# A change to a kernel

A Trainium2 kernel in Tile for eight cores. Each change is traced through the code before it is run; then its result is given, and at the end why.

## The inputs

From the reference program:

~~~python
kernel_name = 'mk_adaln_d1_jaxref_r8_2bd802'
~~~

The reference program's inputs, by name, type and shape, before any split over the cores:

~~~text
L0_attn_x: bfloat16 [8, 512, 128]
L0_attn_Wqkv: bfloat16 [384, 128]
L0_attn_bqkv: bfloat16 [384]
L0_attn_Wout: bfloat16 [128, 128]
L0_attn_bout: bfloat16 [128]
L0_attn_gamma: bfloat16 [128]
L0_attn_beta: bfloat16 [128]
L0_ffn_ln1_w: bfloat16 [128]
L0_ffn_ln1_b: bfloat16 [128]
L0_ffn_w_qkv: bfloat16 [128, 384]
L0_ffn_w_proj: bfloat16 [128, 128]
L0_ffn_ln2_w: bfloat16 [128]
L0_ffn_ln2_b: bfloat16 [128]
L0_ffn_gate_w: bfloat16 [128, 8]
L0_ffn_gate_b: bfloat16 [8]
L0_ffn_w1: bfloat16 [8, 128, 512]
L0_ffn_w2: bfloat16 [8, 512, 128]
L0_c: bfloat16 [8, 128]
L0_wmod: bfloat16 [128, 768]
~~~

## The kernel

This version passes the check below. Parts that the changes do not touch are left out, as marked.

~~~python
# ... lines 1 to 3 stand in the diff
from concourse import mybir
F32 = mybir.dt.float32
BF = mybir.dt.bfloat16
FH = mybir.dt.float16
U32 = mybir.dt.uint32
A = mybir.AluOpType
AF = mybir.ActivationFunctionType
PSUM = bass.MemoryType.PSUM
P = 128
NT = 4
# ... lines 14 to 25 stand in the diff
    def __getitem__(self, k):
        return self.t[k]
class Sched:
    JOINT = ("exp", "tanh")
    OUT = {"pe": 0.2, "act": 0.19, "dve": 0.14, "pool": 0.09}
    def __init__(self, pools):
# ... lines 32 to 43 stand in the diff
                pred.update(lastw.get(k, ()))
                readers.setdefault(k, []).append(o["i"])
            for k in o["w"]:
                if k in self.JOINT:
                    lastw.setdefault(k, []).append(o["i"])
                else:
                    pred.update(lastw.get(k, ()))
                    pred.update(readers.get(k, ()))
# ... lines 52 to 135 stand in the diff
def _consts():
    ident = np.eye(P, dtype=np.float32)
    causal = np.triu(np.ones((64, 64), np.float32))
    causal = np.concatenate([causal, causal], axis=0)
    m16 = (np.arange(P)[:, None] // HE == np.arange(H)[None, :]).astype(np.float32)
    hm = np.repeat(m16.reshape(P, 4, 4).sum(1), P, axis=1)
    bd = np.repeat(m16, HE + 1, axis=1)
    code = np.concatenate([ident * (e + 1) - 1 for e in range(NE)], axis=1)
    iota8 = np.tile(np.arange(NE, dtype=np.float32), (P, 1))
# ... lines 145 to 150 stand in the diff
    e2[0, :, HE] = hi
    e2[1, :, HE] = eps - np.float32(hi)
# ... lines 153 to 159 stand in the diff
    I = {k[3:]: v for k, v in ins.items()}
    x, c = I["attn_x"], I["c"]
    tabs = [nc.inline_tensor(t, name=n) for t, n in zip(_consts(), ("t_id", "t_sel", "t_mask", "t_code"))]
    from contextlib import ExitStack
    with ExitStack() as st:
        cp = st.enter_context(tc.tile_pool(name="cp", bufs=1))
        wk = st.enter_context(tc.tile_pool(name="wk", bufs=NT))
        sp = st.enter_context(tc.tile_pool(name="sp", bufs=1, space=PSUM))
        mp = st.enter_context(tc.tile_pool(name="mp", bufs=1, space=PSUM))
        sch = Sched({"m": (mp, 4), "s": (sp, 2)})
        op, ptile = sch.op, sch.ptile
        def load(shape, dt, name, src, eng=nc.sync):
            t = cp.tile(shape, dt, name=name)
            eng.dma_start(out=t[:], in_=src)
            return t
        def row(v, r=1):
            return v[:].rearrange("(r d) -> r d", r=r)
# ... lines 177 to 182 stand in the diff
        ccol = load([P, 1], BF, "ccol", col(c[0]), nc.scalar)
        wmod = load([P, 6 * P], BF, "wmod", I["wmod"][:], nc.scalar)
# ... lines 185 to 194 stand in the diff
        nc.sync.dma_start(out=lncol[:, 0:1], in_=col(I["ffn_ln1_w"]))
        nc.sync.dma_start(out=lncol[:, 1:2], in_=col(I["ffn_ln1_b"]))
        w2qkv = load([P, 3 * P], BF, "w2qkv", I["ffn_w_qkv"][:])
        wproj = load([P, P], BF, "wproj", I["ffn_w_proj"][:])
        nc.sync.dma_start(out=vecb[0:1, :], in_=row(I["ffn_ln2_w"]))
        nc.sync.dma_start(out=vecb[1:2, :], in_=row(I["ffn_ln2_b"]))
        nc.sync.dma_start(out=vecb[2:3, 0:NE], in_=row(I["ffn_gate_b"]))
        gw = load([P, NE], BF, "gw", I["ffn_gate_w"][:])
        codes = load([P, NE + NE * P], FH, "codes", tabs[3][:])
        w1 = load([P, NE, 512], BF, "w1", I["ffn_w1"].rearrange("e d h -> d e h"))
# ... lines 205 to 218 stand in the diff
        bd = masks[:, 576:576 + 144]
        iota8 = codes[:, 0:NE]
        code = codes[:, NE:NE + NE * P]
        nhalf = cp.tile([P, 4], F32, name="nhalf")
        nc.gpsimd.memset(nhalf[:], -0.5)
        V, G, S, T = nc.vector, nc.gpsimd, nc.scalar, nc.tensor
        th = cp.tile([P, 1], F32, name="th")
        sc = cp.tile([P, 1], FH, name="sc")
        wT = cp.tile([P, 3, P], BF, name="wT")
        mods = cp.tile([P, 2], F32, name="mods")
        scb = cp.tile([P, P], FH, name="scb")
        lncf = cp.tile([P, 2], F32, name="lncf")
        mb = cp.tile([P, 4, P], F32, name="mb")
        gg = cp.tile([P, 2, P], F32, name="gg")
# ... lines 233 to 236 left out
        xb = cp.tile([P, NT, P], F32, name="xb")
# ... lines 238 to 240 left out
        wo2 = cp.tile([P, 2, P], FH, name="wo2")
# ... lines 242 to 244 left out
        bo2 = cp.tile([1, 2, P], FH, name="bo2")
        def setup():
            op("act", 0.1, lambda: S.activation(th[:], ccol[:], AF.Tanh, scale=0.5), ["ccol"], ["th"])
            op("dve", 0.07, lambda: V.scalar_tensor_tensor(out=sc[:], in0=th[:], scalar=1.0, in1=ccol[:], op0=A.add, op1=A.mult), ["th", "ccol"], ["sc"])
            wp = ptile("m", [P, 3, P])
            def f():
                for j in range(3):
                    T.matmul(wp[:, j, :], wq_n[:, j, :], ident, start=(j == 0), stop=(j == 2))
            op("pe", 0.6, f, ["wq_n", "ident"], [wp])
            op("act", 0.37, lambda: S.copy(wT[:], wp[:]), [wp], ["wT"])
            mo_ = ptile("m", [P, 2])
            def f():
                for j in range(2):
                    T.matmul(mo_[:, j:j + 1], wmod[:, j * P:(j + 1) * P], sc[:], start=(j == 0), stop=(j == 1))
            op("pe", 0.2, f, ["wmod", "sc"], [mo_])
            def f():
                V.tensor_scalar(out=mods[:, 0:1], in0=mo_[:, 0:1], scalar1=0.5, scalar2=None, op0=A.mult)
                V.tensor_scalar(out=mods[:, 1:2], in0=mo_[:, 1:2], scalar1=0.5, scalar2=1.0, op0=A.mult, op1=A.add)
            op("dve", 0.13, f, [mo_], ["mods"])
            op("pool", 0.23, lambda: G.tensor_copy(out=scb[:], in_=sc[:, 0:1].to_broadcast([P, P])), ["sc"], ["scb"])
            mbp = ptile("m", [P, 4, P])
            op("pe", 0.53, lambda: T.matmul(mbp[:], scb[:], wmod[:, 2 * P:6 * P], start=True, stop=True), ["scb", "wmod"], [mbp])
            op("act", 0.48, lambda: S.activation(mb[:], mbp[:], AF.Copy, scale=0.5), [mbp], ["mb"])
            def clamp(k, src):
                nm = f"g{k}"
                op("pool", 0.3, lambda: G.tensor_scalar(out=sg[:, k, :], in0=src, scalar1=0.0, scalar2=2.0, op0=A.is_ge, op1=A.mult), ["mb"], ["s" + nm])
                op("pool", 0.26, lambda: G.tensor_scalar(out=sg[:, k, :], in0=sg[:, k, :], scalar1=-1.0, scalar2=1.0, op0=A.add, op1=A.mult), ["s" + nm], ["s" + nm])
                op("pool", 0.4, lambda: G.tensor_tensor(out=gg[:, k, :], in0=sg[:, k, :], in1=src, op=A.mult), ["s" + nm, "mb"], [nm])
                op("pool", 0.26, lambda: G.tensor_scalar(out=gg[:, k, :], in0=gg[:, k, :], scalar1=0.25, scalar2=None, op0=A.max), [nm], [nm])
                op("pool", 0.4, lambda: G.tensor_tensor(out=gg[:, k, :], in0=sg[:, k, :], in1=gg[:, k, :], op=A.mult), ["s" + nm, nm], [nm])
            clamp(0, mb[:, 0, :])
# ... lines 276 to 283 stand in the diff
            op("pe", 0.22, lambda: T.matmul(wop[:], wo_n[:], ident, start=True, stop=True), ["wo_n", "ident"], [wop])
            def f():
                V.tensor_reduce(out=wsum[:, 0:1], in_=wop[:], axis=mybir.AxisListType.X, op=A.add)
                V.tensor_reduce(out=bsum[:, 0:1], in_=va[0:1, 2, :], axis=mybir.AxisListType.X, op=A.add)
                V.tensor_scalar(out=wsum[:, 1:2], in0=wsum[:, 0:1], scalar1=1.0 / P, scalar2=None, op0=A.mult)
                V.tensor_scalar(out=bsum[:, 1:2], in0=bsum[:, 0:1], scalar1=1.0 / P, scalar2=None, op0=A.mult)
                V.tensor_scalar(out=wof[:], in0=wop[:], scalar1=wsum[:, 1:2], scalar2=None, op0=A.subtract)
                V.tensor_scalar(out=bof[:], in0=va[0:1, 2, :], scalar1=bsum[:, 1:2], scalar2=None, op0=A.subtract)
            op("dve", 1.05, f, [wop, "va"], ["wof"])
            op("pool", 0.23, lambda: G.tensor_copy(out=wo2[:, 0, :], in_=wof[:]), ["wof"], ["wo2"])
            op("pool", 0.41, lambda: G.tensor_tensor(out=wo2[:, 1, :], in0=wof[:], in1=gam[:], op=A.mult), ["wof", "gam"], ["wo2"])
            op("pool", 0.23, lambda: G.tensor_copy(out=bo2[:, 0, :], in_=bof[:]), ["wof"], ["wo2"])
            op("pool", 0.41, lambda: G.tensor_tensor(out=bo2[:, 1, :], in0=bof[:], in1=gam[0:1, :], op=A.mult), ["wof", "gam"], ["wo2"])
            op("pool", 0.41, lambda: G.tensor_tensor(out=gbe[:], in0=gg[:, 0, :], in1=va[:, 1, :], op=A.mult), ["g0", "va"], ["gbe"])
            for i in range(NT):
                op("pool", 0.38, lambda i=i: G.tensor_tensor(out=xb[:, i, :], in0=xt[:, i, :], in1=gbe[:], op=A.add), ["xt", "gbe"], [f"xb{i}"])
                if i == 0:
                    op("pool", 0.26, lambda: G.tensor_scalar(out=cb1[:], in0=mb[:, 2, :], scalar1=1.0, scalar2=1.0, op0=A.add, op1=A.mult), ["mb"], ["cb1"])
                    op("pool", 0.13, lambda: G.tensor_copy(out=lncf[:], in_=lncol[:]), ["lncol"], ["lncf"])
            vbp = ptile("m", [P, 2, P])
            def f():
                for k, r in enumerate(("ln2w", "ln2b")):
                    T.matmul(vbp[:, k, :], sel(r), vecb[:], start=(k == 0), stop=(k == 1))
            op("pe", 0.4, f, ["vecb", "sel"], [vbp])
            op("act", 0.27, lambda: S.copy(vb[:], vbp[:]), [vbp], ["vb"])
            clamp(1, mb[:, 3, :])
        def rstd(tag, src_keys, stat, scale=None, eps=1e-5):
            ve = wk.tile([P, 1], F32, name="ve" + tag)
            rs = wk.tile([P, 1], F32, name="rs" + tag)
            if scale is None:
                op("pool", 0.175, lambda: G.tensor_scalar(out=ve[:], in0=stat, scalar1=eps, scalar2=None, op0=A.add), src_keys, [ve.name])
            else:
                op("pool", 0.175, lambda: G.tensor_scalar(out=ve[:], in0=stat, scalar1=scale, scalar2=eps, op0=A.mult, op1=A.add), src_keys, [ve.name])
            op("pool", 0.505, lambda: G.tensor_tensor(out=rs[:], in0=ve[:], in1=nhalf[:, 0:1], op=A.pow), [ve.name], [rs.name])
            return rs[:], rs.name
        def ln_stats(tag, keys, src):
            s6 = wk.tile([P, 6], F32, name="s6" + tag)
            mv = wk.tile([P, 2], F32, name="mv" + tag)
            op("dve", 0.2, lambda: V.bn_stats(out=s6[:], in_=src()), keys, [s6.name])
            op("dve", 0.075, lambda: V.bn_aggr(out=mv[:], in_=s6[:]), [s6.name], [mv.name])
            rs, rk = rstd(tag, [mv.name], mv[:, 1:2])
            return mv[:, 0:1], mv.name, rs, rk
        hT = cp.tile([P, NT, P], FH, name="hT")
        qk = cp.tile([P, NT, 2, P], FH, name="qk")
        vones = cp.tile([P, NT, H, 9], FH, name="vones")
        nc.gpsimd.memset(vones[:, :, :, 8:9], 1.0)
        v2 = cp.tile([P, NT, H, 9], FH, name="v2")
        nc.gpsimd.memset(v2[:, :, :, 8:9], 1.0)
        ktok = cp.tile([P, NT, P], FH, name="ktok")
        x1 = cp.tile([P, NT, P], F32, name="x1")
        h2h = cp.tile([P, NT, P], FH, name="h2h")
        q2 = cp.tile([P, NT, P], FH, name="q2")
        k2m = cp.tile([P, NT, 4, P], FH, name="k2m")
        kr = cp.tile([P, 2], F32, name="kr")
# ... lines 338 to 344 stand in the diff
            mu, mk, rs, rk = ln_stats("x", ["xt"], lambda: xt[:, i, :])
# ... lines 346 to 374 stand in the diff
                sps = ptile("s", [P, 2, 8, 64])
                def f(half=half, sps=sps):
                    for s in range(2):
                        for j in range(4):
                            for g2 in range(2):
# ... lines 380 to 386 stand in the diff
            ss = [1] if i == 0 else [0, 1]
            kv = ptile("m", [P, 2, 144])
            def f():
# ... lines 390 to 396 stand in the diff
            av = ptile("m", [P, H, 9])
            for half in range(2):
                def f(half=half):
                    avf = av[:].rearrange("p h f -> p (h f)")
                    if half == 0:
                        T.matmul(avf, ones2, epsr, start=True, stop=False)
                        for s in ss:
                            T.matmul(avf[64 * s:64 * s + 64], qk[:, i, 0, 64 * s:64 * s + 64], kvs[:, s, :], start=False, stop=False)
                    for s in range(2):
# ... lines 406 to 425 stand in the diff
            rs1, rk1 = rstd("o", ["ssq" + n], ssq[:], scale=1.0 / P)
            op("dve", 0.263, lambda: V.scalar_tensor_tensor(out=x1[:, i, :], in0=ops_[:, 1, :], scalar=rs1, in1=xb[:, i, :], op0=A.mult, op1=A.add), [ops_, rk1, "xb" + n], ["x1" + n])
            mu2, mk2, rs2, rk2 = ln_stats("1", ["x1" + n], lambda: x1[:, i, :])
            t2 = wk.tile([P, P], F32, name="t2")
            op("dve", 0.263, lambda: V.scalar_tensor_tensor(out=t2[:], in0=x1[:, i, :], scalar=mu2, in1=cb1[:], op0=A.subtract, op1=A.mult), ["x1" + n, mk2, "cb1"], ["t2" + n])
            op("dve", 0.263, lambda: V.scalar_tensor_tensor(out=h2h[:, i, :], in0=t2[:], scalar=rs2, in1=mb[:, 1, :], op0=A.mult, op1=A.add), ["t2" + n, rk2, "mb"], ["h2h" + n])
            mu3, mk3, rs3, rk3 = ln_stats("2", ["h2h" + n], lambda: h2h[:, i, :])
            hh = wk.tile([P, P], FH, name="hh")
# ... lines 434 to 447 stand in the diff
                op("dve", 0.07, lambda: V.tensor_scalar(out=kr[:, 0:1], in0=ksum[:], scalar1=1.0 / P, scalar2=None, op0=A.mult), ["ksum"], ["kr"])
            kc = wk.tile([P, P], FH, name="kc")
            op("dve", 0.258, lambda: V.tensor_scalar(out=kc[:], in0=qp[:, 1, :], scalar1=kr[:, 0:1], scalar2=None, op0=A.subtract), [qp, "kr"], ["kc" + n])
            op("act", 0.158, lambda: S.copy(q2[:, i, :], qp[:, 0, :]), [qp], ["q2" + n])
            op("dve", 0.335, lambda: V.tensor_tensor(out=k2m[:, i], in0=kc[:, None, :].to_broadcast([P, 4, P]), in1=hmd, op=A.mult), ["kc" + n, "masks"], ["k2m" + n])
            op("act", 0.158, lambda: S.copy(v2[:, i, :, 0:8], qp[:, 2, :].rearrange("p (h f) -> p h f", h=H)), [qp], ["v2" + n])
        def block(kt, qt):
            sch.tile = qt
            for half in range(2):
                sps = ptile("s", [P, 2, 4, P])
                def f(half=half, sps=sps):
                    for j in range(4):
# ... lines 460 to 466 stand in the diff
        def stage_b(i, cc):
            sch.tile = i
            n = str(i)
            native = i >= 1
            acc = ptile("m", [P, H, 9])
            for part in (range(3), range(3, 4)):
                def f(part=part):
# ... lines 474 to 493 stand in the diff
            xn = wk.tile([P, P], FH, name="xn")
# ... lines 495 to 507 stand in the diff
            dg = wk.tile([P, NE, P], FH, name="dg")
            xm = wk.tile([P, NE, P], FH, name="xm")
            op("dve", 0.13, lambda: V.max(out=mx[:], in_=lg[:]), [lg], ["mx" + n])
            op("dve", 0.13, lambda: V.max_index(out=ix[:], in_max=mx[:], in_values=lg[:]), [lg, "mx" + n], ["ix" + n])
# ... lines 512 to 518 stand in the diff
                    op("act", 0.478, lambda xmp=xmp: S.copy(xm[:, 4:8, :], xmp[:]), [xmp], [f"xm{n}1"])
            op("dve", 0.07, lambda: V.tensor_scalar(out=oh[:], in0=iota8, scalar1=ix[:, 0:1], scalar2=1.0 if native else 0.5, op0=A.is_equal, op1=A.mult), ["ix" + n, "codes"], ["oh" + n])
            hp = ptile("m", [P, 4, P])
            def f():
# ... lines 523 to 529 stand in the diff
            else:
                sq = wk.tile([P, 4, P], F32, name="sq", bufs=1)
                op("act", 0.478, lambda: S.activation(sq[:], hp[:], AF.Square), [hp], ["sq" + n])
                op("dve", 0.6, lambda: V.scalar_tensor_tensor(out=sq[:], in0=sq[:], scalar=1.0 / 0.044715, in1=hp[:], op0=A.add, op1=A.mult), ["sq" + n, hp], ["sq" + n])
                op("act", 0.52, lambda: S.activation(sq[:], sq[:], AF.Tanh, scale=0.044715 * 0.7978845608028654), ["sq" + n], ["sq" + n, "tanh"])
                op("dve", 0.6, lambda: V.scalar_tensor_tensor(out=g[:], in0=sq[:], scalar=1.0, in1=hp[:], op0=A.add, op1=A.mult), ["sq" + n, hp], ["g" + n])
            ym = wk.tile([P, NE, P], BF, name="ym")
            for hf in range(2):
                yq = ptile("m", [P, 4, P])
# ... lines 539 to 545 stand in the diff
                    op("act", 0.478, lambda yq=yq: S.activation(ym[:, 4:8, :], yq[:], AF.Copy, scale=1.0 if native else 0.5), [yq], [f"ym{n}1"])
            mo = ptile("m", [P, P])
            def f():
                T.matmul(mo[:], aT[:], wproj[:], start=True, stop=False)
# ... lines 550 to 556 stand in the diff
            def f():
                cc.remote_dma_broadcast_einops(every[:, i], fin[:, i, :], remote_sem=cc.sems[i], repeat="R p f -> S p R f")
                cc.wait_inc(cc.sems[i], 16, acquire=[every[:, i]])
                nc.sync.dma_start(out=out[:, i * P:(i + 1) * P, :].rearrange("r p d -> p r d"), in_=every[:, i])
            op("pool", 1.5, f, ["fin" + n], ["out" + n])
        with tc.collective(replica_groups=[list(range(8))], shared_outs=[every[:]], sems=NT) as cc:
            setup()
            for i in range(NT):
                stage_a(i)
            for n in range(NT):
                for kt, qt in [(k, n) for k in range(n + 1)] + [(n, q) for q in range(n)]:
                    block(kt, qt)
            for i in range(NT):
                stage_b(i, cc)
            with tc.manual_schedule():
                sch.run()
~~~

## The check

Each version is built for the chip and then run in the instruction-level simulator with its race detector on. The run must end, and the outputs must be finite and agree with the reference within bounds. A version can fail by a data race, a semaphore race, a deadlock, NaN or inf, wrong values, a read of memory that it has not written, or a refusal by the build. The simulator fills memory that was never written with NaN and refuses most reads of bytes that still belong to an earlier tile. Tile gives a tile its slot at its first write; tiles of one tag take their slots in the order in which the code first writes them, while other ready work may be reordered; a deadlock over slots is found when the kernel is built.

## Change 1, to the kernel above

~~~diff
--- before.py
+++ after.py
@@ -1,3 +1,4 @@
+import random
 import numpy as np
 import concourse.bass as bass
 import concourse.tile as tile
@@ -14,12 +15,14 @@
 H = 16
 HE = 8
 NE = 8
-ROWS_A = ["bq", "bk", "bv", "bout", "gamma", "beta"]
+ROWS_A = ["bq", "bk", "bv", "one", "eps", "eps2"]
 ROWS_B = ["ln2w", "ln2b", "gate_b"]
-RI = {n: i for rows in (ROWS_A, ROWS_B) for i, n in enumerate(rows)}
+ROWS_C = ["bout", "gamma", "beta"]
+RI = {n: i for rows in (ROWS_A, ROWS_B, ROWS_C) for i, n in enumerate(rows)}
 NR = len(ROWS_A)
 SHIFT = 72.0
-TILE_BIAS = 4.0
+TILE_BIAS = 2.0
+TICK, TICK0 = 3.4133, 1.6
 class PTile:
     def __init__(self, pool, shape, dt):
         self.pool, self.shape, self.dt, self.t = pool, shape, dt, None
@@ -32,12 +35,11 @@
         self.pools, self.ops, self.avail, self.tile = pools, [], {}, 0
     def ptile(self, pool, shape, dt=F32):
         return PTile(pool, shape, dt)
-    def op(self, eng, dur, fn, r=(), w=()):
-        self.ops.append(dict(eng=eng, dur=dur, fn=fn, r=list(r), w=list(w), tile=self.tile, i=len(self.ops)))
-    def run(self):
+    def op(self, eng, dur, fn, r=(), w=(), cols=0, fixed=False):
+        self.ops.append(dict(eng=eng, dur=dur, fn=fn, r=list(r), w=list(w), tile=self.tile, i=len(self.ops), cols=cols, fixed=fixed))
+    def prepare(self):
         ops = self.ops
-        lastw, readers = {}, {}
-        users = {}
+        lastw, readers, users = {}, {}, {}
         for o in ops:
             pred = set()
             for k in o["r"]:
@@ -52,84 +54,126 @@
                     lastw[k] = [o["i"]]
                     readers[k] = []
             pred.discard(o["i"])
-            for k in set(x for x in o["r"] + o["w"] if isinstance(x, PTile)):
+            o["ps"] = set(x for x in o["r"] + o["w"] if isinstance(x, PTile))
+            for k in o["ps"]:
                 users.setdefault(k, []).append(o["i"])
+            o["new"] = [k for k in o["w"] if isinstance(k, PTile) and users[k] == [o["i"]]]
             o["pred"] = pred
             o["t0"] = max([self.avail.get(k, 0.0) for k in o["r"] if isinstance(k, str)] + [0.0])
-        succ = [[] for _ in ops]
+        self.users = users
+        self.succ = [[] for _ in ops]
         for o in ops:
             for p in o["pred"]:
-                succ[p].append(o["i"])
-        cpl = [0.0] * len(ops)
+                self.succ[p].append((o["i"], self.OUT[ops[p]["eng"]] if ops[p]["eng"] != o["eng"] or o["eng"] == "dve" else 0.0))
+        self.cpl = [0.0] * len(ops)
         for o in reversed(ops):
             i = o["i"]
-            cpl[i] = o["dur"] + max([cpl[j] + self.OUT[o["eng"]] for j in succ[i]] + [0.0])
-        prio = [cpl[o["i"]] - TILE_BIAS * o["tile"] for o in ops]
+            self.cpl[i] = o["dur"] + max([self.cpl[j] + lat for j, lat in self.succ[i]] + [0.0])
+    def plan(self, extra=None):
+        ops = self.ops
+        prio = [self.cpl[o["i"]] - TILE_BIAS * o["tile"] for o in ops]
+        if extra:
+            prio = [p + e for p, e in zip(prio, extra)]
         npred = [len(o["pred"]) for o in ops]
-        fin = [None] * len(ops)
-        ready = {o["i"]: o["t0"] for o in ops if not o["pred"]}
-        free = dict.fromkeys(("pe", "act", "dve", "pool"), 0.0)
+        rt = [o["t0"] for o in ops]
+        ready = {e: [] for e in ("pe", "act", "dve", "pool")}
+        for o in ops:
+            if not o["pred"]:
+                ready[o["eng"]].append(o["i"])
+        free = dict.fromkeys(ready, 0.0)
         slots = {p: [0.0] * n for p, (_, n) in self.pools.items()}
-        where = {}
-        left = {k: len(v) for k, v in users.items()}
-        order = []
-        def slot(o):
-            t = 0.0
-            for k in o["w"]:
-                if isinstance(k, PTile) and k not in where:
-                    av = [x for x in slots[k.pool] if x is not None]
-                    if not av:
-                        return None
-                    t = max(t, min(av))
-            return t
+        where, start, order = {}, [0.0] * len(ops), []
+        left = {k: len(v) for k, v in self.users.items()}
+        ticks = {}
+        end = 0.0
         while len(order) < len(ops):
             best = None
-            for e in free:
+            for e, lst in ready.items():
                 cand = []
-                for i, t in ready.items():
-                    if ops[i]["eng"] == e:
-                        s = slot(ops[i])
-                        if s is not None:
-                            cand.append((max(t, s), i))
+                for i in lst:
+                    t = rt[i]
+                    for k in ops[i]["new"]:
+                        av = [x for x in slots[k.pool] if x is not None]
+                        t = max(t, min(av)) if av else None
+                        if t is None:
+                            break
+                    if t is not None:
+                        cand.append((t, i))
                 if not cand:
                     continue
                 te = max(free[e], min(cand)[0])
-                pick = max((prio[i], -i) for t, i in cand if t <= te + 0.02)
-                i = -pick[1]
-                key = (te, -pick[0], i)
+                p, i = max((prio[i], -i) for t, i in cand if t <= te + 0.02)
+                key = (te, -p, -i)
                 if best is None or key < best:
                     best = key
             if best is None:
-                raise RuntimeError(str([(k.pool, k.shape, [(ops[u]['eng'], ops[u]['r'], ops[u]['tile'], npred[u], u in ready) for u in users[k] if fin[u] is None]) for k in where if left[k]] + [ops[i]['w'] for i in ready]))
+                return 1e9, None, None, None
             te, _, i = best
             o = ops[i]
-            for k in o["w"]:
-                if isinstance(k, PTile) and k not in where:
-                    av = [(x, n) for n, x in enumerate(slots[k.pool]) if x is not None]
-                    where[k] = min(av)[1]
-                    slots[k.pool][where[k]] = None
-            o["start"] = te
-            end = te + o["dur"]
-            free[o["eng"]] = end
-            fin[i] = end
-            del ready[i]
+            for k in o["new"]:
+                where[k] = min((x, n) for n, x in enumerate(slots[k.pool]) if x is not None)[1]
+                slots[k.pool][where[k]] = None
+            dur = o["dur"]
+            if o["eng"] == "pe":
+                tick = int((te + TICK0) / TICK)
+                if not o["fixed"] and ticks.get(tick - 1, 0) >= 3060:
+                    dur *= 0.62 if ticks.get(tick - 2, 0) >= 3060 else 0.5
+                tick = int((te + dur / 2 + TICK0) / TICK)
+                ticks[tick] = ticks.get(tick, 0) + o["cols"]
+            o["rdur"] = dur
+            start[i] = te
+            fin = te + dur
+            end = max(end, fin)
+            free[o["eng"]] = fin
+            ready[o["eng"]].remove(i)
             order.append(i)
-            for k in set(x for x in o["r"] + o["w"] if isinstance(x, PTile)):
+            for k in o["ps"]:
                 left[k] -= 1
                 if left[k] == 0:
-                    slots[k.pool][where[k]] = end + 0.1
-            for j in succ[i]:
+                    slots[k.pool][where[k]] = fin + 0.1
+            for j, lat in self.succ[i]:
                 npred[j] -= 1
+                rt[j] = max(rt[j], fin + lat)
                 if npred[j] == 0:
-                    ready[j] = max([ops[j]["t0"]] + [fin[p] + (self.OUT[ops[p]["eng"]] if ops[p]["eng"] != ops[j]["eng"] or ops[j]["eng"] == "dve" else 0.0) for p in ops[j]["pred"]])
+                    ready[ops[j]["eng"]].append(j)
+        return end, order, where, start
+    def search(self, rounds, seed=1):
+        rnd = random.Random(seed)
+        n = len(self.ops)
+        best, ex = self.plan()[0], [0.0] * n
+        for _ in range(rounds):
+            new = list(ex)
+            kind = rnd.random()
+            if kind < 0.3:
+                for i in rnd.sample(range(n), 4):
+                    new[i] += rnd.gauss(0, 6)
+            elif kind < 0.65:
+                a = rnd.randrange(n)
+                d = rnd.gauss(0, 5)
+                for i in range(a, min(n, a + rnd.randrange(2, 40))):
+                    new[i] += d
+            else:
+                t, e, d = rnd.randrange(NT), rnd.choice(("pe", "act", "dve", "pool")), rnd.gauss(0, 3)
+                for o in self.ops:
+                    if o["tile"] == t and o["eng"] == e:
+                        new[o["i"]] += d
+            v = self.plan(new)[0]
+            if v <= best:
+                best, ex = v, new
+        return best, ex
+    def run(self, rounds=0):
+        self.prepare()
+        _, ex = self.search(rounds) if rounds else (0, None)
+        end, order, where, start = self.plan(ex)
+        ops, users = self.ops, self.users
+        for i in order:
+            ops[i]["start"] = start[i]
         for i in order:
             o = ops[i]
-            for k in o["w"]:
-                if isinstance(k, PTile) and k.t is None:
-                    pool = self.pools[k.pool][0]
-                    k.t = pool.tile(k.shape, k.dt, name=f"{k.pool}{where[k]}")
+            for k in o["new"]:
+                k.t = self.pools[k.pool][0].tile(k.shape, k.dt, name=f"{k.pool}{where[k]}")
             o["fn"]()
-        self.end = max(fin)
+        self.end = end
 def input_shard_spec():
     ax = ("core_a", "core_b", "hbm")
     return {"L0_attn_x": (ax, None, None), "L0_c": (ax, None)}
@@ -145,6 +189,13 @@
     sel = np.zeros((NR, NR, P), np.float32)
     for r in range(NR):
         sel[r, r] = 1
+    e1 = np.float32(1e-4)
+    seq = np.zeros((NR, 2, P), np.float32)
+    for k in range(2):
+        seq[k, k] = 1
+        seq[3, k] = 1
+        seq[4, k] = np.float16(e1)
+        seq[5, k] = e1 - np.float32(np.float16(e1))
     eps = np.float32(1e-4 * 8 ** 0.5)
     hi = np.float16(eps)
     e2 = np.zeros((NR, H, HE + 1), np.float32)
@@ -153,7 +204,7 @@
     ones2 = np.zeros((NR, P), np.float32)
     ones2[0:2] = 1
     f = lambda *t: np.concatenate(t, axis=1).astype(np.float16)
-    return f(ident), f(sel.reshape(NR, -1), e2.reshape(NR, -1), ones2), f(causal, hm, bd), f(iota8, code)
+    return f(ident), f(sel.reshape(NR, -1), e2.reshape(NR, -1), ones2, seq.reshape(NR, -1)), f(causal, hm, bd), f(iota8, code)
 def kernel(tc, ins, outs):
     nc = tc.nc
     out = outs[0]
@@ -177,6 +228,8 @@
         def col(v):
             return v.rearrange("(p o) -> p o", o=1)
         veca = cp.tile([len(ROWS_A), P], BF, name="veca")
+        vecc = cp.tile([len(ROWS_C), P], BF, name="vecc")
+        nc.gpsimd.memset(veca[:], 1.0)
         vecb = cp.tile([len(ROWS_B), P], BF, name="vecb")
         nc.gpsimd.memset(vecb[:], 0.0)
         xt = load([P, NT, P], BF, "xt", x[0].rearrange("(t p) d -> p t d", p=P))
@@ -185,10 +238,10 @@
         ident_t = load([P, P], FH, "ident", tabs[0][:])
         wq_n = load([P, 3, P], BF, "wq_n", I["attn_Wqkv"].rearrange("(j p) d -> p j d", p=P))
         nc.sync.dma_start(out=veca[0:3, :], in_=row(I["attn_bqkv"], 3))
-        nc.sync.dma_start(out=veca[3:4, :], in_=row(I["attn_bout"]))
-        nc.sync.dma_start(out=veca[4:5, :], in_=row(I["attn_gamma"]))
-        nc.sync.dma_start(out=veca[5:6, :], in_=row(I["attn_beta"]))
-        sel_t = load([NR, NR * P + 144 + P], FH, "sel_t", tabs[1][:])
+        sel_t = load([NR, NR * P + 144 + P + 2 * P], FH, "sel_t", tabs[1][:])
+        nc.sync.dma_start(out=vecc[0:1, :], in_=row(I["attn_bout"]))
+        nc.sync.dma_start(out=vecc[1:2, :], in_=row(I["attn_gamma"]))
+        nc.sync.dma_start(out=vecc[2:3, :], in_=row(I["attn_beta"]))
         wo_n = load([P, P], BF, "wo_n", I["attn_Wout"][:])
         masks = load([P, P * 4 + 64 + 144], FH, "masks", tabs[2][:])
         lncol = cp.tile([P, 2], BF, name="lncol")
@@ -205,14 +258,15 @@
         w2 = cp.tile([P, 4, NE, P], BF, name="w2")
         for cc_ in range(4):
             nc.sync.dma_start(out=w2[:, cc_], in_=I["ffn_w2"][:, cc_ * P:(cc_ + 1) * P, :].rearrange("e p d -> p e d"))
-        sch.avail.update({"xt": 2.9, "ccol": 3.3, "wmod": 4.2, "ident": 3.4, "wq_n": 4.3, "veca": 6.0, "sel": 6.5,
+        sch.avail.update({"xt": 2.9, "ccol": 3.3, "wmod": 4.2, "ident": 3.4, "wq_n": 4.3, "veca": 5.2, "sel": 5.6, "vecc": 6.6,
                           "wo_n": 7.0, "masks": 7.6, "lncol": 8.5, "w2qkv": 9.0, "wproj": 9.5, "vecb": 11.0, "codes": 12.0,
                           "w1": 16.0, "w2": 20.0})
         ident = ident_t[:]
         def sel(r, n=P):
-            k = len(ROWS_A) if r in ROWS_A else len(ROWS_B)
+            k = next(len(rows) for rows in (ROWS_A, ROWS_B, ROWS_C) if r in rows)
             return sel_t[0:k, RI[r] * P:RI[r] * P + n]
         epsr = sel_t[0:2, NR * P:NR * P + 144]
+        seq = sel_t[:, NR * P + 144 + P:]
         ones2 = sel_t[0:2, NR * P + 144:NR * P + 144 + P]
         causal = masks[:, 0:64]
         hmd = masks[:, 64:64 + 512].rearrange("p (j t) -> p j t", j=4)
@@ -276,8 +330,8 @@
             vap = ptile("m", [P, 3, P])
             def f():
                 for k, r in enumerate(("gamma", "beta", "bout")):
-                    T.matmul(vap[:, k, :], sel(r), veca[:], start=(k == 0), stop=(k == 2))
-            op("pe", 0.6, f, ["veca", "sel"], [vap])
+                    T.matmul(vap[:, k, :], sel(r), vecc[:], start=(k == 0), stop=(k == 2))
+            op("pe", 0.6, f, ["vecc", "sel"], [vap])
             op("act", 0.37, lambda: S.copy(va[:], vap[:]), [vap], ["va"])
             op("pool", 0.41, lambda: G.tensor_tensor(out=gam[:], in0=gg[:, 0, :], in1=va[:, 0, :], op=A.mult), ["g0", "va"], ["gam"])
             wop = ptile("m", [P, P])
@@ -338,7 +392,6 @@
         pt = cp.tile([P, NT, NT, H, P], BF, name="pt")
         fin = cp.tile([P, NT, P], BF, name="fin")
         every = cp.tile([P, NT, 8, P], BF, name="every")
-        C = 1.7
         def stage_a(i):
             sch.tile = i
             n = str(i)
@@ -346,29 +399,28 @@
             xh = wk.tile([P, P], FH, name="xh")
             op("dve", 0.223, lambda: V.tensor_scalar(out=xh[:], in0=xt[:, i, :], scalar1=mu, scalar2=rs, op0=A.subtract, op1=A.mult), ["xt", mk, rk], ["xh" + n])
             xT = ptile("m", [P, P], FH)
-            op("pe", 0.11 * C, lambda: T.transpose(xT[:], xh[:], ident), ["xh" + n, "ident"], [xT])
+            op("pe", 0.11, lambda: T.transpose(xT[:], xh[:], ident), ["xh" + n, "ident"], [xT], cols=128)
             op("act", 0.344, lambda: S.activation(hT[:, i, :], xT[:], AF.Identity, scale=mods[:, 1:2], bias=mods[:, 0:1]), [xT, "mods"], ["hT" + n])
             qkp = ptile("m", [P, 3, P])
             def f():
-                for j, r in enumerate(("bq", "bk")):
-                    T.matmul(qkp[:, j, :], veca[:], sel(r), start=(j == 0), stop=False)
+                for j in range(2):
+                    T.matmul(qkp[:, j, :], veca[:], seq[:, j * P:(j + 1) * P], start=(j == 0), stop=False)
                 T.matmul(qkp[:, 2, :], sel("bv"), veca[:], start=False, stop=False)
-            op("pe", 0.35 * C, f, ["veca", "sel", "xh" + n], [qkp])
+            op("pe", 0.43, f, ["veca", "sel", "xh" + n], [qkp], cols=18)
             def f():
                 for j in range(2):
                     T.matmul(qkp[:, j, :], wT[:, j, :], hT[:, i, :], start=False, stop=False)
                 T.matmul(qkp[:, 2, :], hT[:, i, :], wT[:, 2, :], start=False, stop=True)
-            op("pe", 0.35 * C, f, ["wT", "hT" + n], [qkp])
-            ee = wk.tile([P, 2, P], F32, name="ee")
-            rr = wk.tile([P, 2, P], F32, name="rr")
-            op("act", 0.264, lambda: S.activation(ee[:], qkp[:, 0:2, :], AF.Exp), [qkp], ["ee" + n])
-            op("dve", 0.331, lambda: V.tensor_scalar(out=rr[:], in0=qkp[:, 0:2, :], scalar1=0.0, scalar2=1e-4, op0=A.max, op1=A.add), [qkp], ["rr" + n])
+            op("pe", 0.33, f, ["wT", "hT" + n], [qkp], cols=384)
+            ee = wk.tile([P, 2, P], FH, name="ee")
+            op("act", 0.264, lambda: S.activation(ee[:], qkp[:, 0:2, :], AF.Exp, bias=-1.0001), [qkp], ["ee" + n])
             op("act", 0.158, lambda: S.copy(vones[:, i, :, 0:8], qkp[:, 2, :].rearrange("p (h f) -> p h f", h=H)), [qkp], ["vones" + n])
-            op("dve", 0.335, lambda: V.scalar_tensor_tensor(out=qk[:, i], in0=ee[:], scalar=1.0, in1=rr[:], op0=A.min, op1=A.add), ["ee" + n, "rr" + n], ["qk" + n])
+            op("dve", 0.13, lambda: V.tensor_scalar(out=ee[:], in0=ee[:], scalar1=1.0, scalar2=1e-4, op0=A.min, op1=A.add), ["ee" + n], ["ee" + n])
+            op("dve", 0.331, lambda: V.tensor_tensor(out=qk[:, i], in0=ee[:], in1=qkp[:, 0:2, :], op=A.max), ["ee" + n, qkp], ["qk" + n])
             km = wk.tile([P, 4, P], FH, name="km")
             op("dve", 0.335, lambda: V.tensor_tensor(out=km[:], in0=qk[:, i, 1, None, :].to_broadcast([P, 4, P]), in1=hmd, op=A.mult), ["qk" + n, "masks"], ["km" + n])
             kT = ptile("m", [P, P], FH)
-            op("pe", 0.11 * C, lambda: T.transpose(kT[:], qk[:, i, 1, :], ident), ["qk" + n], [kT])
+            op("pe", 0.11, lambda: T.transpose(kT[:], qk[:, i, 1, :], ident), ["qk" + n], [kT], cols=128)
             op("act", 0.158, lambda: S.copy(ktok[:, i, :], kT[:]), [kT], ["ktok" + n])
             am = wk.tile([P, 4, 4, 64], BF, name="am", bufs=3)
             for half in range(2):
@@ -380,7 +432,7 @@
                                 g = 2 * half + g2
                                 T.matmul(sps[64 * s:64 * s + 64, g2, j, :], km[32 * g:32 * g + 32, j, 64 * s:64 * s + 64],
                                          qk[32 * g:32 * g + 32, i, 0, 64 * s:64 * s + 64], start=True, stop=True)
-                op("pe", 0.3 * C, f, ["km" + n, "qk" + n], [sps])
+                op("pe", 0.3, f, ["km" + n, "qk" + n], [sps], cols=256)
                 op("dve", 0.602, lambda half=half, sps=sps: V.tensor_tensor(
                     out=am[:, 2 * half:2 * half + 2], in0=sps[:, :, 0:4, :],
                     in1=causal[:, None, None, :].to_broadcast([P, 2, 4, 64]), op=A.mult), [sps, "masks"], [f"am{n}{half}"])
@@ -390,7 +442,7 @@
                 for t in range(i):
                     T.matmul(kv[:], ktok[:, t, :], vones[:, t].rearrange("p h f -> p (h f)")[:, None, :].to_broadcast([P, 2, 144]), start=(t == 0), stop=False)
                 T.matmul(kv[:, 1, :], ktok[0:64, i, :], vones[0:64, i].rearrange("p h f -> p (h f)"), start=(i == 0), stop=True)
-            op("pe", (0.13 + 0.2 * i) * C, f, [f"ktok{t}" for t in range(i + 1)] + [f"vones{t}" for t in range(i + 1)], [kv])
+            op("pe", 0.23 + 0.3 * i, f, [f"ktok{t}" for t in range(i + 1)] + [f"vones{t}" for t in range(i + 1)], [kv])
             kvs = wk.tile([P, 2, 144], BF, name="kvs")
             op("dve", 0.369 if i else 0.22, lambda: V.tensor_tensor(out=kvs[:, ss[0]:2, :], in0=kv[:, ss[0]:2, :], in1=bd[:, None, :].to_broadcast([P, len(ss), 144]), op=A.mult),
                [kv, "masks"], ["kvs" + n])
@@ -406,20 +458,20 @@
                         r = slice(64 * s, 64 * s + 64)
                         for h in range(8 * half, 8 * half + 8):
                             T.matmul(av[r, h, :], am[r, h // 4, h % 4, :], vones[r, i, h, :], start=False, stop=(h == H - 1))
-                op("pe", (0.8 if half == 0 else 0.5) * C, f, [f"am{n}{half}", "vones" + n, "qk" + n, "kvs" + n, "sel"], [av])
+                op("pe", 0.95 if half == 0 else 0.43, f, [f"am{n}{half}", "vones" + n, "qk" + n, "kvs" + n, "sel"], [av])
             den = wk.tile([P, H], F32, name="dena")
             ao = wk.tile([P, H, HE], FH, name="aoa")
             op("dve", 0.165, lambda: V.reciprocal(out=den[:], in_=av[:, :, 8]), [av], ["dena" + n])
             op("dve", 0.202, lambda: V.tensor_tensor(out=ao[:], in0=av[:, :, 0:8], in1=den[:, :, None].to_broadcast([P, H, HE]), op=A.mult), [av, "dena" + n], ["aoa" + n])
             aTp = ptile("m", [P, P], FH)
             aT = wk.tile([P, P], FH, name="aTa")
-            op("pe", 0.11 * C, lambda: T.transpose(aTp[:], ao[:].rearrange("p h f -> p (h f)"), ident), ["aoa" + n], [aTp])
+            op("pe", 0.11, lambda: T.transpose(aTp[:], ao[:].rearrange("p h f -> p (h f)"), ident), ["aoa" + n], [aTp], cols=128)
             op("act", 0.158, lambda: S.copy(aT[:], aTp[:]), [aTp], ["aTa" + n])
             ops_ = ptile("m", [P, 2, P])
             def f():
                 T.matmul(ops_[:], sel_t[0:1, NR * P + 144:NR * P + 144 + P], bo2[:], start=True, stop=False)
                 T.matmul(ops_[:], aT[:], wo2[:], start=False, stop=True)
-            op("pe", 0.35 * C, f, ["aTa" + n, "wo2", "sel"], [ops_])
+            op("pe", 0.43, f, ["aTa" + n, "wo2", "sel"], [ops_], cols=256)
             jk = wk.tile([P, P], FH, name="jk")
             ssq = wk.tile([P, 1], F32, name="ssq")
             op("act", 0.251, lambda: S.activation(jk[:], ops_[:, 0, :], AF.Square, accum_out=ssq[:]), [ops_], ["ssq" + n])
@@ -434,14 +486,14 @@
             op("dve", 0.223, lambda: V.tensor_scalar(out=hh[:], in0=h2h[:, i, :], scalar1=mu3, scalar2=rs3, op0=A.subtract, op1=A.mult), ["h2h" + n, mk3, rk3], ["hh" + n])
             hhT = ptile("m", [P, P], FH)
             xnT = wk.tile([P, P], FH, name="xnT")
-            op("pe", 0.11 * C, lambda: T.transpose(hhT[:], hh[:], ident), ["hh" + n], [hhT])
+            op("pe", 0.11, lambda: T.transpose(hhT[:], hh[:], ident), ["hh" + n], [hhT], cols=128)
             op("act", 0.344, lambda: S.activation(xnT[:], hhT[:], AF.Identity, scale=lncf[:, 0:1], bias=lncf[:, 1:2]), [hhT, "lncf"], ["xnT" + n])
             qp = ptile("m", [P, 3, P])
             def f():
                 T.matmul(qp[:, 1, :], w2qkv[:, P:2 * P], xnT[:], start=True, stop=False)
                 T.matmul(qp[:, 0, :], w2qkv[:, 0:P], xnT[:], start=False, stop=False)
                 T.matmul(qp[:, 2, :], xnT[:], w2qkv[:, 2 * P:3 * P], start=False, stop=True)
-            op("pe", 0.35 * C, f, ["xnT" + n, "w2qkv"], [qp])
+            op("pe", 0.33, f, ["xnT" + n, "w2qkv"], [qp], cols=384)
             if i == 0:
                 ksum = wk.tile([P, 1], F32, name="ksum", bufs=1)
                 op("dve", 0.198, lambda: V.tensor_reduce(out=ksum[:], in_=qp[:, 1, :], axis=mybir.AxisListType.X, op=A.add), [qp], ["ksum"])
@@ -460,7 +512,7 @@
                         for g2 in range(2):
                             g = half * 2 + g2
                             T.matmul(sps[:, g2, j, :], k2m[32 * g:32 * g + 32, kt, j, :], q2[32 * g:32 * g + 32, qt, :], start=True, stop=True)
-                op("pe", 0.3, f, [f"k2m{kt}", f"q2{qt}"], [sps])
+                op("pe", 0.44, f, [f"k2m{kt}", f"q2{qt}"], [sps], cols=256)
                 op("act", 0.904, lambda half=half, sps=sps: S.activation(
                     pt[:, qt, kt, 8 * half:8 * half + 8, :], sps[:].rearrange("p a b q -> p (a b) q"), AF.Exp, bias=-SHIFT, scale=8 ** -0.5),
                     [sps], [f"pt{qt}{kt}{half}", "exp"])
@@ -474,20 +526,20 @@
                     for kt in part:
                         for h in range(H):
                             T.matmul(acc[:, h, :], pt[:, i, kt, h, :], v2[:, kt, h, :], start=(kt == 0 and h == 0), stop=(kt == NT - 1 and h == H - 1))
-                op("pe", 0.42 * len(part), f, [f"pt{n}{kt}{hf}" for kt in part for hf in range(2)] + [f"v2{kt}" for kt in part], [acc])
+                op("pe", 0.465 * len(part), f, [f"pt{n}{kt}{hf}" for kt in part for hf in range(2)] + [f"v2{kt}" for kt in part], [acc], cols=144 * len(part), fixed=True)
             den = wk.tile([P, H], F32, name="denb")
             ao = wk.tile([P, H, HE], FH, name="aob")
             op("dve", 0.165, lambda: V.reciprocal(out=den[:], in_=acc[:, :, 8]), [acc], ["denb" + n])
             op("dve", 0.202, lambda: V.tensor_tensor(out=ao[:], in0=acc[:, :, 0:8], in1=den[:, :, None].to_broadcast([P, H, HE]), op=A.mult), [acc, "denb" + n], ["aob" + n])
             aTp = ptile("m", [P, P], FH)
             aT = wk.tile([P, P], FH, name="aTb")
-            op("pe", 0.11, lambda: T.transpose(aTp[:], ao[:].rearrange("p h f -> p (h f)"), ident), ["aob" + n], [aTp])
+            op("pe", 0.11, lambda: T.transpose(aTp[:], ao[:].rearrange("p h f -> p (h f)"), ident), ["aob" + n], [aTp], cols=128)
             op("dve", 0.198, lambda: V.tensor_copy(out=aT[:], in_=aTp[:]), [aTp], ["aTb" + n])
             h3 = ptile("m", [P, P])
             def f():
                 T.matmul(h3[:], ident, h2h[:, i, :], start=True, stop=False)
                 T.matmul(h3[:], aT[:], wproj[:], start=False, stop=True)
-            op("pe", 0.25, f, ["h2h" + n, "aTb" + n, "wproj"], [h3])
+            op("pe", 0.25, f, ["h2h" + n, "aTb" + n, "wproj"], [h3], cols=256)
             mu, mk, rs, rk = ln_stats("3", [h3], lambda: h3[:])
             t3 = wk.tile([P, P], F32, name="t3")
             op("dve", 0.263, lambda: V.scalar_tensor_tensor(out=t3[:], in0=h3[:], scalar=mu, in1=vb[:, 0, :], op0=A.subtract, op1=A.mult), [h3, mk, "vb"], ["t3" + n])
@@ -495,13 +547,13 @@
             op("dve", 0.263, lambda: V.scalar_tensor_tensor(out=xn[:], in0=t3[:], scalar=rs, in1=vb[:, 1, :], op0=A.mult, op1=A.add), ["t3" + n, rk, "vb"], ["xn" + n])
             xTp = ptile("m", [P, P], FH)
             xT = wk.tile([P, P], FH, name="xT3")
-            op("pe", 0.11, lambda: T.transpose(xTp[:], xn[:], ident), ["xn" + n], [xTp])
+            op("pe", 0.11, lambda: T.transpose(xTp[:], xn[:], ident), ["xn" + n], [xTp], cols=128)
             op("dve", 0.198, lambda: V.tensor_copy(out=xT[:], in_=xTp[:]), [xTp], ["xT3" + n])
             lg = ptile("m", [P, NE])
             def f():
                 T.matmul(lg[:], sel("gate_b"), vecb[:, 0:NE], start=True, stop=False)
                 T.matmul(lg[:], xT[:], gw[:], start=False, stop=True)
-            op("pe", 0.2, f, ["xT3" + n, "vecb", "sel"], [lg])
+            op("pe", 0.2, f, ["xT3" + n, "vecb", "sel"], [lg], cols=8)
             mx = wk.tile([P, 8], F32, name="mx")
             ix = wk.tile([P, 8], U32, name="ix")
             oh = wk.tile([P, NE], F32, name="oh")
@@ -512,7 +564,7 @@
             op("dve", 0.39, lambda: V.tensor_scalar(out=dg[:].rearrange("p e t -> p (e t)"), in0=code, scalar1=ix[:, 0:1], scalar2=None, op0=A.is_equal), ["ix" + n, "codes"], ["dg" + n])
             for hf in range(2):
                 xmp = ptile("m", [P, 4, P])
-                op("pe", 0.27, lambda hf=hf, xmp=xmp: T.matmul(xmp[:], xn[:], dg[:, 4 * hf:4 * hf + 4, :], start=True, stop=True), ["xn" + n, "dg" + n], [xmp])
+                op("pe", 0.43, lambda hf=hf, xmp=xmp: T.matmul(xmp[:], xn[:], dg[:, 4 * hf:4 * hf + 4, :], start=True, stop=True), ["xn" + n, "dg" + n], [xmp], cols=512)
                 if hf == 0:
                     op("dve", 0.602, lambda xmp=xmp: V.tensor_copy(out=xm[:, 0:4, :], in_=xmp[:]), [xmp], [f"xm{n}0"])
                 else:
@@ -523,7 +575,7 @@
                 for ch in range(4):
                     for e in range(NE):
                         T.matmul(hp[:, ch, :], w1[:, e, ch * P:(ch + 1) * P], xm[:, e, :], start=(ch == 0 and e == 0), stop=(ch == 3 and e == NE - 1))
-            op("pe", 2.15, f, [f"xm{n}0", f"xm{n}1", "w1"], [hp])
+            op("pe", 3.41, f, [f"xm{n}0", f"xm{n}1", "w1"], [hp], cols=4096)
             g = wk.tile([P, 4, P], BF, name="g")
             if native:
                 op("act", 0.478, lambda: S.activation(g[:], hp[:], AF.Gelu_apprx_tanh), [hp, "exp", "tanh"], ["g" + n])
@@ -539,7 +591,7 @@
                 def f(hf=hf, yq=yq):
                     for ch in range(4):
                         T.matmul(yq[:], g[:, ch, :], w2[:, ch, 4 * hf:4 * hf + 4, :], start=(ch == 0), stop=(ch == 3))
-                op("pe", 1.05, f, ["g" + n, "w2"], [yq])
+                op("pe", 1.7, f, ["g" + n, "w2"], [yq], cols=2048)
                 if hf == 0:
                     op("dve", 0.602, lambda yq=yq: V.tensor_tensor(out=ym[:, 0:4, :], in0=yq[:], in1=oh[:, 0:4, None].to_broadcast([P, 4, P]), op=A.mult), [yq, "oh" + n], [f"ym{n}0"])
                 else:
@@ -550,7 +602,7 @@
                 T.matmul(mo[:], ident, h2h[:, i, :], start=False, stop=False)
                 for e in range(NE):
                     T.matmul(mo[:], ident if e < 4 else dg[:, e, :], ym[:, e, :], start=False, stop=(e == NE - 1))
-            op("pe", 0.7, f, [f"ym{n}0", f"ym{n}1", "dg" + n, "h2h" + n, "aTb" + n, "wproj"], [mo])
+            op("pe", 1.07, f, [f"ym{n}0", f"ym{n}1", "dg" + n, "h2h" + n, "aTb" + n, "wproj"], [mo], cols=1280)
             t4 = wk.tile([P, P], F32, name="t4")
             op("dve", 0.2, lambda: V.tensor_tensor(out=t4[:], in0=mo[:], in1=gg[:, 1, :], op=A.mult), [mo, "g1"], ["t4" + n])
             op("dve", 0.2, lambda: V.tensor_tensor(out=fin[:, i, :], in0=t4[:], in1=x1[:, i, :], op=A.add), ["t4" + n, "x1" + n], ["fin" + n])
~~~

### Trace

1. Hunks in order.
 - `import random`.
 - Row tables: `ROWS_A` becomes bq, bk, bv, one, eps, eps2. A new `ROWS_C` holds bout, gamma, beta. `TILE_BIAS` goes from 4 to 2; `TICK` constants are added.
 - `Sched`: `run` is split into `prepare`, `plan`, `search`, `run`; `op` gains `cols` and `fixed`.
 - `_consts`: `seq` [6,2,128] is appended to the second table.
 - Loads: `veca` gets a Pool memset of 1.0; `vecc` [3,128] is new; `sel_t` is 256 columns wider.
 - `sel` also looks in `ROWS_C`, `seq` is a new slice of `sel_t`, and the `vap` matmuls move to `vecc`.
 - `stage_a`: bias matmuls use `seq`; `rr` goes; `ee` becomes fp16; Exp takes `bias=-1.0001`; two DVE ops replace the old pair.
 - Everywhere else: planned durations and `cols`, and `fixed=True` on the `acc` op.

2. Table columns. The second table concatenates 6*128 = 768, then 144, then 128, then 256, in total 1296. The tile is `NR * P + 144 + P + 2 * P` = 768+144+128+256 = 1296. `seq = sel_t[:, NR * P + 144 + P:]` starts at 1040 and has 256 columns, so `seq[:, j * P:(j + 1) * P]` is [6,128] for j = 0 and 1. `ones2` and `epsr` keep offsets 912 and 768. The indices agree.

3. Does `sel` still select the right row for the moved vectors? `RI` gives bout 0, gamma 1, beta 2. For "gamma", `next(...)` yields k = 3 and the slice is `sel_t[0:3, 128:256]`, whose row 1 is ones. Against `vecc` [3,128], row 1 is broadcast to all partitions, and the DMA put gamma in `vecc[1:2, :]`. beta and bout match rows 2 and 0. "bv" has k = 6 and row 2. "gate_b" keeps k = 3 and row 2 with `vecb`. K is equal on both operands in every case.

4. Are all bytes of `veca` written before the first matmul? `nc.gpsimd.memset(veca[:], 1.0)` covers 6 partitions, and the later `veca[0:3, :]` DMA overwrites three. Tile sees the overlapping writes and the later matmul read, and orders them. Rows 3 to 5 remain 1.0, exact in bf16. For `vecc`, three one-row DMAs cover all three rows before `vap` reads it. No NaN row is left to be multiplied by a zero selector.

5. Bias matmul, j = 0: out[m,n] = sum over r of veca[r,m]*seq[r,n] = bq[m] + 1 + fp16(1e-4) + residual. The residual is under half of the fp16 subnormal step and rounds to nothing, an error near 3e-8. j = 1 gives bk likewise. `start=(j == 0)` clears the bank's bits; the PSUM page of the Trainium skill has a later matmul without the flag overwrite where the bit is clear and add where set. So columns 128 to 383 are overwritten first, then the second op adds the wT products. [128,3,128] fp32 is 1536 bytes, one bank.

6. Is the feature map the same? Let x be the projection with its bias; PSUM now holds y = x + 1.0001. Exp with bias -1.0001 gives exp(x). The DVE op gives min(exp(x),1) + 1e-4. The final op takes the larger of that and y. For x = 2: 1.0001 against 3.0001, result 3.0001; the old form gave 1 + 2.0001. For x = -1: 0.3680 against 0.0001, result 0.3680, the old value. Since exp(x) is at least 1 + x, the maximum always picks the right branch. The identity holds.

7. Could fp16 `ee` overflow where F32 did not? It needs x above about 11. x comes from a layer-normed, modulated row through the projection, so that is improbable. An inf there would become 1 through `A.min`, leaving only a strict check of intermediates as a concern. The final `qk` was fp16 already, so rounding is of the same order.

8. Operand legality. Exp reads PSUM and writes fp16 SBUF; a numeric Exp bias is already used as `bias=-SHIFT`. The in-place min/add uses identical access patterns on SBUF. `tensor_tensor` max has one PSUM input, `qkp`, and one SBUF input, within the skill page's limit of one PSUM tensor input for VectorE. All start at partition 0. Pool's new memset targets SBUF.

9. Dependencies for `ee`: Exp writes "ee"+n; the in-place op reads and writes that key, so its predecessor is Exp; the max op reads "ee"+n and `qkp`. `qkp` has the Exp, the vones copy and the max as users, so `left` reaches zero only after all three. Tile still supplies the semaphores for these accesses.

10. Planner rewrite. `o["new"]` is set when `users[k] == [o["i"]]` straight after the append, thus only for the first toucher, which writes the tile. Every later user reads or writes k and has the earlier writer as predecessor, so it follows in `order`. `rt[j] = max(rt[j], fin + lat)` reproduces the old ready time. In `p, i = max((prio[i], -i) ...)` the outer i is negated; `key = (te, -p, -i)` restores it. `where` is set before the release in `left[k] == 0`. `sch.run()` has rounds = 0, so `ex` is None and `search` is not entered.

11. Can `plan` return None for the order, by holding all four "m" slots? `acc` for tiles 0, 1, 2 can wait for kt = 3 with three slots held. Tile 3's acc needs q2 of tile 3, so it cannot be the fourth before stage_a(3) ends. One slot then serves stage_a(3), unless `qkp` takes it before `xT`. Both become ready on "xh", but `xT` has the longer path through the ACT op, so the larger `cpl` picks it first. A stall is not shown; exact greedy order cannot be totalled by hand.

12. `am` has `bufs=3` for four tiles, and `TILE_BIAS` now lets tiles overlap more. A cycle needs tile 3's first am write emitted before tile 0's second `av` half. Each tile puts some 3 us of DVE work before and in am, while tile 0's `av` halves on PE keep higher priority: a bias gap of 6 against a path difference near 1 or 2. Tile 0's reads should be emitted much earlier. Other wk tags allocated per tile have four buffers for four tiles.

13. Space: `rr` of 1024 bytes per buffer goes, `ee` halves, `sel_t` grows 512 bytes and `vecc` 256. The net falls.

14. Weighing: the riskiest new access is the rewritten `qk` from y in PSUM, closed by the `seq` rows and the `A.max` line. The residual risks are a slot stall from the changed greedy order and the fp16 Exp. Neither is demonstrated, so the forecast is that the version should pass.

Verdict before the run: it passes the check (chance of passing: 86 in 100).

### Result

The version produced NaN or inf.

~~~text
concourse.bass_interp.WorkerFailure: Worker process crashed during simulation: 1 (exit code 1)
Worker 1 raised bass_rust.NonfiniteError: ee_198 has 35 nonfinite elements, 0.1068115234375%
~~~

## Trying a fix

Step 7 already names this fault. The message's `ee_198` is the fp16 `ee`, whose [128, 2, 128] tile has 32768 elements; 35 of them are 0.1068115234375%. Exp overflowed there, before `A.min` could clamp. Allocating `ee` in F32 supplies the missing range.

~~~diff
--- before.py
+++ after.py
@@ -413,5 +413,5 @@
                 T.matmul(qkp[:, 2, :], hT[:, i, :], wT[:, 2, :], start=False, stop=True)
             op("pe", 0.33, f, ["wT", "hT" + n], [qkp], cols=384)
-            ee = wk.tile([P, 2, P], FH, name="ee")
+            ee = wk.tile([P, 2, P], F32, name="ee")
             op("act", 0.264, lambda: S.activation(ee[:], qkp[:, 0:2, :], AF.Exp, bias=-1.0001), [qkp], ["ee" + n])
             op("act", 0.158, lambda: S.copy(vones[:, i, :, 0:8], qkp[:, 2, :].rearrange("p (h f) -> p h f", h=H)), [qkp], ["vones" + n])
~~~

The kernel before the change held exp of the same projection in F32, so the range suffices; after `A.min` the value is at most 1.0001, and `A.max` restores the linear branch in `qk`. `ee` grows by 512 bytes in each of four buffers, less than the removed `rr` gave back. The planned order is unchanged and was already built. What remains is a race or bound that the early stop hid. Chance of passing: 90 in 100.

The patched version passed the check.

The run confirms that `ee` in `F32` removes the overflow at the Exp's store; the patched version was not run on a chip. It cures the fault rather than hiding it, adds no order, and keeps the planner, `seq` and the `A.max` form. It gives up only the fp16 intermediate. No run tested the planner or the table hunks alone. The printed code shows no other place that needs the mend.

## Why change 1 failed

The deciding rule is that the check rejects a nonfinite element in an intermediate tile that an arithmetic op then reads, even where that op would turn it into the right value. Before the change the `F32` tile protected the Exp's store, since exp(x) overflows fp32 only near x = 88.

On a chip the clamp should absorb the inf (not run), so only the checker objects.

The trace in hindsight. Step 7 reached the spot and closed it wrongly: "It needs x above about 11. x comes from a layer-normed, modulated row through the projection, so that is improbable." No weight scale, modulation size or input range was worked out to support "improbable". The step also named "a strict check of intermediates" as a concern, yet the check lists NaN or inf as a class of its own, beside wrong values, so the concern had to be settled. Step 14 then left it as a residual risk.

The printed code gave a warning: the old line kept `ee` in F32, with the clamp only in a later DVE op. The printed lines do not give the input range, so they prove a hazard rather than the count of 35.

Step 13's net holds: `rr` and the halved `ee` free 1536 bytes per buffer against 768 added. Step 5's error is about 1.7e-8 rather than near 3e-8, which is harmless. Step 11's stall and step 12's `am` cycle were left unproved, but neither occurred: the failing version was built and reached the simulator, and a deadlock over slots is found at the build. The patched version has the same planner and the same planned durations, and ran to the end.

To carry over. When a change narrows a tile's dtype, find the largest value that is stored there and compare it with the new range; for an unclamped Exp into fp16 the argument must stay below about 11.09. A clamp in the next op does not help where the check rejects inf in intermediates.
